# A change to a kernel

A Trainium2 kernel in raw Bass. Each change is traced through the code before it is run; then its result is given, and at the end why.

## The inputs

From the reference program:

~~~python
kernel_name = 'mk_decoder_postln_d1_seqx_r8_b4d205'
~~~

The reference program's inputs, by name, type and shape:

~~~text
x: float32 [32, 64, 128]
ctx_1024: float32 [32, 64, 128]
L0_attn_Wqkv: float32 [384, 128]
L0_attn_Wout: float32 [128, 128]
L0_xattn_Wq: float32 [128, 128]
L0_xattn_bq: float32 [128]
L0_xattn_Wk: float32 [128, 128]
L0_xattn_bk: float32 [128]
L0_xattn_Wv: float32 [128, 128]
L0_xattn_bv: float32 [128]
L0_xattn_Wo: float32 [128, 128]
L0_xattn_bo: float32 [128]
L0_ffn_Wr: float32 [128, 8]
L0_ffn_W1: float32 [8, 128, 512]
L0_ffn_b1: float32 [8, 512]
L0_ffn_W2: float32 [8, 512, 128]
L0_ffn_b2: float32 [8, 128]
~~~

## The kernel

This version passes the check below. Parts that the changes do not touch are left out, as marked.

~~~python
from contextlib import ExitStack
import concourse.bass as bass
from concourse import mybir
import numpy as np
F32 = mybir.dt.float32
ALU = mybir.AluOpType
ACT = mybir.ActivationFunctionType
AX = mybir.AxisListType
P = 128
BATCH, SEQ, D = 32, 64, 128
PAIRS = BATCH // 2
HEADS, DH = 16, 8
SCALE = 1.0 / float(np.sqrt(DH))
SOFTMAX_EPS = 1e-6
CLIP_FLOOR = float(np.exp(-50.0))
LN_EPS = 1e-5
E = 8
FF = 512
FJ = FF // P
# ... lines 20 to 22 left out
ESLOT = PAIRS * PSLOT
DSLOT = E * PSLOT
BSLOT = E * CAP
A, B = 0, 1
def need(eng, sem, count):
    if isinstance(count, int) and count <= 0:
        return
    eng.wait_ge(sem, count)
def capped(n):
    return min(n, PAIRS) if isinstance(n, int) else n
def peeled(eng, count, body, first=1):
    for m in range(first):
        body(m)
    with eng.Fori(first, count) as m:
        body(m)
# ... lines 38 to 45 stand in the diff
        run(i)
    for i in range(PAIRS, PAIRS + 3):
        run(i)
def decoder_kernel(nc, t_in, out):
    with ExitStack() as ctx:
        def sb(name, shape):
            return ctx.enter_context(nc.sbuf_tensor(name, shape, F32))
        def sem(name):
            return ctx.enter_context(nc.semaphore(name))
        def sem2(name):
            return [sem(name + "_self"), sem(name + "_cross")]
        xT = sb("xT", [P, PAIRS * P])
        cT = sb("cT", [P, PAIRS * P])
        xnat = sb("xnat", [P, PAIRS, D])
        x1b_all = sb("x1b_all", [P, PAIRS, D])
        x2_all = sb("x2_all", [P, PAIRS, D])
        logits = sb("logits", [P, PAIRS, E])
        ident = sb("ident", [P, P])
        hmask = sb("hmask", [P, 4, SEQ])
        before = sb("before", [P, P])
        rank = sb("rank", [P, E])
        slotno = sb("slotno", [P, PSLOT])
# ... lines 68 to 75 stand in the diff
        bv_cols = sb("bv_cols", [P, P])
        bo_all = sb("bo_all", [P, D])
        wr = sb("wr", [P, E])
# ... lines 79 to 96 stand in the diff
        VE = [sb(f"VE{n}", [P, 1]) for n in (A, B)]
        RS = [sb(f"RS{n}", [P, 1]) for n in (A, B)]
        XN = [sb(f"XN{n}", [P, D]) for n in (A, B)]
        x2T = sb("x2T", [P, P])
        rmax = sb("rmax", [P, PAIRS])
# ... lines 102 to 110 left out
        x2s = [sb(f"x2s{n}", [P, D]) for n in range(2)]
# ... lines 112 to 114 left out
        w2 = [sb(f"w2_{n}", [P, FJ, D]) for n in range(2)]
        HT = [sb(f"HT{n}", [P, FJ, ESLOT]) for n in range(2)]
        yg_in = [sb(f"yg_in{n}", [P, 4, BSLOT]) for n in range(2)]
        yg = [sb(f"yg{n}", [P, 4, P]) for n in range(2)]
        res = [sb(f"res{n}", [P, D]) for n in range(2)]
        bank = [ctx.enter_context(nc.psum_tensor(f"bank{n}", [P, 512], F32)) for n in range(8)]
        S_bank = [bank[0], bank[1]]
        PT_bank = [bank[2], bank[3]]
        QV_bank = bank[4]
        K_bank = bank[5]
        O_bank = bank[6]
# ... lines 126 to 140 stand in the diff
        ye_done = [sem("ye_done0"), sem("ye_done1")]
        h_done, h_ready_act, h_ready_dve = sem("h_done"), sem("h_ready_act"), sem("h_ready_dve")
        y_ready = [sem("yexp_ready0"), sem("yexp_ready1")]
        x2s_ready = [sem("x2s_ready0"), sem("x2s_ready1")]
        d_done = [sem("d_done0"), sem("d_done1")]
        buf_ready = [sem("buf_ready0"), sem("buf_ready1")]
        ygin_ready = [sem("ygin_ready0"), sem("ygin_ready1")]
        ygt_done = [sem("ygt_done0"), sem("ygt_done1")]
        yg_ready = [sem("yg_ready0"), sem("yg_ready1")]
        c_done = [sem("c_done0"), sem("c_done1")]
        fr_ready, fst, fmv = [sem("fr0"), sem("fr1")], [sem("fst0"), sem("fst1")], [sem("fmv0"), sem("fmv1")]
        fve, frs, res_ready = [sem("fve0"), sem("fve1")], [sem("frs0"), sem("frs1")], [sem("res0"), sem("res1")]
        router, rz_ready, rexp_ready = sem("router"), sem("rz_ready"), sem("rexp_ready")
        chosen_ready, pos_done, disp_ready, gdisp_ready = sem("chosen_ready"), sem("pos_done"), sem("disp_ready"), sem("gdisp_ready")
# ... lines 155 to 161 stand in the diff
            def load(dst, name, s, view=None):
                src = t_in[name] if view is None else view
                sp.dma_start(dst, src).then_inc(s, 16)
                return 1
            half = PAIRS * P // 8
            n = load(xT[:, 0:half], "xT", first_in, t_in["xT"][:, 0:half])
            n += load(wq[A][:], "wq_self", first_in) + load(wk[A][:], "wk_self", first_in)
# ... lines 169 to 179 stand in the diff
            def weights(e, k):
                sp.dma_start(w1[k][:], t_in["w1"][bass.ds(e, 1)].rearrange("o c f -> c (o f)")).then_inc(w_in[k], 16)
                sp.dma_start(w2[k][:], t_in["w2"][bass.ds(e, 1)].rearrange("o (j p) c -> p (o j) c", p=P)).then_inc(w_in[k], 16)
            weights(0, 0)
            weights(1, 1)
# ... lines 185 to 188 left out
            with sp.Fori(0, PAIRS // 2) as m:
                for k in range(2):
                    sp.wait_ge(res_ready[k], m + 1)
                    sp.dma_start(out[bass.ds(2 * m + k, 1)].rearrange("o t c -> t (o c)"), res[k][:]).then_inc(out_done, 16)
            sp.wait_ge(out_done, 16 * PAIRS)
        @block.gpsimd
        def _(pool):
            for n in (A, B):
# ... lines 197 to 210 stand in the diff
                need(pool, k_done[n], u)
                src = xt_view[n][:, bass.ds(u, 1)].rearrange("p o b k -> p (o b) k")
                nc.gpsimd.tensor_copy(xs[n][:], src.unsqueeze(2).broadcast_to([P, 2, 2, SEQ])).then_inc(xs_ready[n], 1)
# ... lines 214 to 235 stand in the diff
                nc.gpsimd.tensor_copy(x2s[k][:], x2_all[:, bass.ds(p, 1)].rearrange("p o c -> p (o c)"))\
                    .then_inc(x2s_ready[k], 1)
            for k in range(2):
                copy_x2(k, k)
            with pool.Fori(1, PAIRS // 2) as m:
# ... lines 241 to 248 left out
            def copy_yg(p, k):
                d = yg_in[k][:].rearrange("p n (e s) -> p n e s", s=CAP)
                for b in range(2):
                    nc.gpsimd.tensor_copy(d[:, b], yv[:, bass.ds(p, 1), b].rearrange("p o e s -> p (o e) s"))
                    last = nc.gpsimd.tensor_copy(d[:, 2 + b], gv[:, bass.ds(p, 1), b].rearrange("p o e s -> p (o e) s"))
                last.then_inc(ygin_ready[k], 1)
# ... lines 255 to 267 left out
        def _(act):
            def spread_queries(n, u):
                need(act, qv_done[n], u + 1)
                need(act, s_done[n], 2 * u)
                for g in range(4):
                    r = slice(32 * g, 32 * g + 32)
                    src = QV_bank[r, 0:P].rearrange("p (b q) -> p b q", b=2)
                    if n == A:
                        last = nc.scalar.activation(QZ[n][r, :, g], src, ACT.Copy)
                    else:
                        last = nc.scalar.activation(QZ[n][r, :, g], src, ACT.Identity, bias=bias[r, 0:1])
# ... lines 279 to 289 stand in the diff
                nc.scalar.activation(PZ[n][:, b], PZ[n][:, b], ACT.Exp, scale=SCALE).then_inc(p_ready[n], 1)
            def turned_probs(n, u, b):
                need(act, t_done[n], 2 * u + b + 1)
# ... lines 293 to 303 stand in the diff
                    need(act, qv_done[B], u)
                    nc.scalar.activation(x1T[:].rearrange("p b q -> p (b q)"), Y_bank[:, P:2 * P], ACT.Copy)\
                        .then_inc(xt_ready[n], 1)
                else:
                    need(act, lg_done, u)
                    nc.scalar.activation(x2T[:], Y_bank[:, P:2 * P], ACT.Copy).then_inc(xt_ready[n], 1)
            def keep_logits(u):
                need(act, lg_done, u + 1)
                nc.scalar.activation(logits[:, bass.ds(u, 1)].rearrange("p o e -> p (o e)"), Y_bank[:, 2 * P:2 * P + E],
# ... lines 313 to 343 stand in the diff
            bufv = buf[:].rearrange("p e (u s) -> p u e s", s=PSLOT)
            with act.Fori(0, PAIRS // 2) as m:
                act.wait_ge(d_done[0], m + 1)
                nc.scalar.activation(bufv[:, bass.ds(2 * m, 1)].rearrange("p o e s -> p (o e) s"),
                                     bank[0][:, 0:DSLOT].rearrange("p (e s) -> p e s", s=PSLOT), ACT.Copy).then_inc(buf_ready[0], 1)
            def hidden(e, k, j, m):
                act.wait_ge(h_done, FJ * e + j + 1)
                if not isinstance(m, int) or m > 0:
                    act.wait_ge(ye_done[k], m)
                nc.scalar.activation(HT[k][:, j], bank[j][:, 0:ESLOT], ACT.Relu,
                                     bias=b1[:, bass.ds(e, 1), j]).then_inc(h_ready_act, 1)
            def experts(m):
                for k in range(2):
# ... lines 357 to 362 left out
                    nc.scalar.activation(yexp[:, bass.ds(2 * m, 1)].rearrange("p o s -> p (o s)"), bank[4][:, 0:ESLOT],
                                         ACT.Identity, bias=b2[:, bass.ds(2 * m, 1)]).then_inc(y_ready[0], 1)
# ... lines 365 to 367 left out
            def keep_turned(m):
                for k in range(2):
                    act.wait_ge(ygt_done[k], m + 1)
                    need(act, c_done[k], m)
                    nc.scalar.activation(yg[k][0:BSLOT].rearrange("p n c -> p (n c)"), bank[k][0:BSLOT, :], ACT.Copy)\
                        .then_inc(yg_ready[k], 1)
            peeled(act, PAIRS // 2, keep_turned)
        @block.tensor
        def _(pe):
# ... lines 377 to 405 stand in the diff
                need(pe, km_ready[n], u + 1)
                need(pe, z_ready[n], 2 * u + b)
                for gp in range(2):
                    last = mm(S_bank[n][:, 256 * gp:256 * gp + 256], QZ[n][:, b, 2 * gp:2 * gp + 2], KM[n][:, b],
# ... lines 410 to 416 stand in the diff
                last.then_inc(t_done[n], 1)
# ... lines 418 to 525 stand in the diff
            pe.wait_ge(bo_ready, 1)
            pipeline(pe, iteration)
            pe.wait_ge(chosen_ready, 1)
            mm(bank[6][:, 0:PAIRS * E], before[:], chosen[:].rearrange("p u e -> p (u e)"), start=True, stop=True)\
                .then_inc(pos_done, 1)
            pe.wait_ge(disp_ready, 1)
            def dispatch(m):
                for k in range(2):
                    need(pe, x2s_ready[k], m + 1)
                    need(pe, buf_ready[k], m)
                    mm(bank[k][:, 0:DSLOT], x2s[k][:], disp[:, bass.ds(2 * m + k, 1)].rearrange("p o e s -> p (o e s)"),
# ... lines 537 to 547 left out
            def down(e, k, m):
# ... lines 549 to 552 left out
                for j in range(FJ):
                    last = mm(bank[4 + k][:, 0:ESLOT], w2[k][:, j], HT[k][:, j], start=(j == 0), stop=(j == FJ - 1))
                last.then_inc(ye_done[k], 1)
# ... lines 556 to 567 left out
            def turn_pair(k, m):
# ... lines 569 to 571 left out
                for n in range(4):
                    last = nc.tensor.transpose(bank[k][0:BSLOT, P * n:P * n + P], yg_in[k][:, n], ident[:])
                last.then_inc(ygt_done[k], 1)
            def combine(k, m):
                pe.wait_ge(yg_ready[k], m + 1)
                need(pe, fr_ready[k], m)
                for b in range(2):
                    last = mm(bank[6 + k][:, 0:D], yg[k][0:BSLOT, 2 + b], yg[k][0:BSLOT, b], start=(b == 0), stop=(b == 1))
                last.then_inc(c_done[k], 1)
# ... lines 581 to 592 left out
        def _(dve):
            V = nc.vector
            def mask_keys(n, u):
                need(dve, k_done[n], u + 1)
                need(dve, s_done[n], 2 * u)
                src = K_bank[:, 0:P].rearrange("p (b k) -> p b k", b=2)
                if n == A:
                    V.tensor_tensor(KM[n][:], src.unsqueeze(2).broadcast_to([P, 2, 4, SEQ]), headed(hmask[:], 2), ALU.mult)\
                        .then_inc(km_ready[n], 1)
                else:
                    for b in range(2):
                        last = V.scalar_tensor_tensor(KM[n][:, b], headed(src[:, b], 4), bias[:, 1:2], hmask[:],
                                                      ALU.add, ALU.mult)
                    last.then_inc(km_ready[n], 1)
            def row_max(n, u, b):
                need(dve, s_done[n], 2 * u + b + 1)
                V.tensor_reduce(MX[n][:, b], S_bank[n][:].rearrange("p (h k) -> p h k", k=SEQ), AX.X, ALU.max)\
                    .then_inc(mx_ready[n], 1)
            def less_max(n, u, b):
                need(dve, mx_ready[n], 2 * u + b + 1)
# ... lines 613 to 639 stand in the diff
                    x = xnat[:, bass.ds(u, 1)]
                else:
                    need(dve, x1b_ready, u + 1)
                    x = x1b_all[:, bass.ds(u, 1)]
                V.tensor_tensor(R[n][:], Y_bank[:, 0:D], x.rearrange("p o c -> p (o c)"), ALU.add).then_inc(r_ready[n], 1)
                need(dve, r_ready[n], u + 1)
                V.bn_stats(ST[n][:], R[n][:]).then_inc(st_ready[n], 1)
                dve.wait_ge(rest_in, 16 * REST)
                need(dve, st_ready[n], u + 1)
                V.bn_aggr(MV[n][:], ST[n][:]).then_inc(mv_ready[n], 1)
                need(dve, mv_ready[n], u + 1)
                V.tensor_scalar(VE[n][:], MV[n][:, 1:2], LN_EPS, None, ALU.add).then_inc(ve_ready[n], 1)
            def layer_norm(n, u):
                need(dve, rs_ready[n], u + 1)
                need(dve, xt_done[n], u)
                need(dve, x1b_ready if n == A else x2_kept, u)
                V.tensor_scalar(XN[n][:], R[n][:], MV[n][:, 0:1], RS[n][:], ALU.subtract, ALU.mult)\
                    .then_inc(xn_ready[n], 1)
# ... lines 658 to 696 stand in the diff
                count[0] += 1
                ins.then_inc(router, 1)
                dve.wait_ge(router, count[0])
            wide = lambda t: t[:].unsqueeze(2).broadcast_to([P, PAIRS, E])
            dve.wait_ge(lg_ready, PAIRS)
            then(V.tensor_reduce(rmax[:], logits[:], AX.X, ALU.max))
            V.tensor_tensor(rz[:], logits[:], wide(rmax), ALU.subtract).then_inc(rz_ready, 1)
            dve.wait_ge(rexp_ready, 1)
            then(V.tensor_reduce(rmax[:], prob[:], AX.X, ALU.add))
            then(V.reciprocal(rmax[:], rmax[:]))
            then(V.tensor_tensor(prob[:], prob[:], wide(rmax), ALU.mult))
            left = prob
            for k in range(TOPK):
                then(V.tensor_reduce(rmax[:], left[:], AX.X, ALU.max))
                then(V.tensor_tensor(cand[:], left[:], wide(rmax), ALU.is_equal))
# ... lines 712 to 718 left out
            V.tensor_tensor(chosen[:], pick[0][:], pick[1][:], ALU.add).then_inc(chosen_ready, 1)
# ... lines 720 to 724 left out
            V.tensor_tensor(disp[:].rearrange("p u e s -> p (u e) s"), headed(slotno[:], PAIRS * E),
                            flat(place).unsqueeze(2).broadcast_to([P, PAIRS * E, PSLOT]), ALU.is_equal).then_inc(disp_ready, 1)
# ... lines 727 to 732 left out
            V.tensor_tensor(gdisp[:].rearrange("p u e s -> p (u e) s"), disp[:].rearrange("p u e s -> p (u e) s"),
                            flat(gate).unsqueeze(2).broadcast_to([P, PAIRS * E, PSLOT]), ALU.mult).then_inc(gdisp_ready, 1)
# ... lines 735 to 745 left out
            def odd_result(m):
                dve.wait_ge(ye_done[1], m + 1)
                V.tensor_scalar(yexp[:, bass.ds(2 * m + 1, 1)].rearrange("p o s -> p (o s)"), bank[5][:, 0:ESLOT],
                                b2[:, bass.ds(2 * m + 1, 1)], None, ALU.add).then_inc(y_ready[1], 1)
# ... lines 750 to 753 left out
            def sum_stats(k, m):
                dve.wait_ge(c_done[k], m + 1)
                need(dve, res_ready[k], m)
                V.tensor_tensor(R[k][:], bank[6 + k][:, 0:D], x2_all[:, bass.ds(2 * m + k, 1)].rearrange("p o c -> p (o c)"),
                                ALU.add).then_inc(fr_ready[k], 1)
                dve.wait_ge(fr_ready[k], m + 1)
                V.bn_stats(ST[k][:], R[k][:]).then_inc(fst[k], 1)
                dve.wait_ge(rest_in, 16 * REST)
                dve.wait_ge(fst[k], m + 1)
                V.bn_aggr(MV[k][:], ST[k][:]).then_inc(fmv[k], 1)
                dve.wait_ge(fmv[k], m + 1)
                V.tensor_scalar(VE[k][:], MV[k][:, 1:2], LN_EPS, None, ALU.add).then_inc(fve[k], 1)
            def finish(m):
                for k in range(2):
                    sum_stats(k, m)
                for k in range(2):
                    dve.wait_ge(frs[k], m + 1)
                    need(dve, out_done, 32 * m)
                    V.tensor_scalar(res[k][:], R[k][:], MV[k][:, 0:1], RS[k][:], ALU.subtract, ALU.mult)\
                        .then_inc(res_ready[k], 1)
            peeled(dve, PAIRS // 2, finish)
FIRST = 6
REST = 17
def kernel(x, ctx_1024, L0_attn_Wqkv, L0_attn_Wout, L0_xattn_Wq, L0_xattn_bq, L0_xattn_Wk, L0_xattn_bk, L0_xattn_Wv,
           L0_xattn_bv, L0_xattn_Wo, L0_xattn_bo, L0_ffn_Wr, L0_ffn_W1, L0_ffn_b1, L0_ffn_W2, L0_ffn_b2):
# ... lines 779 to 787 stand in the diff
    tok, batch = row % SEQ, row // SEQ
    hh = (row // DH) % 4
    f = np.float32
    slot = np.where(batch[:, None, None] == np.arange(2)[None, :, None], np.arange(CAP)[None, None, :], -2)
    arrays = {
        "xT": c(x.reshape(PAIRS * P, D).T),
# ... lines 794 to 803 stand in the diff
        "w1": c(np.asarray(L0_ffn_W1)), "w2": c(np.asarray(L0_ffn_W2)),
        "b1": c(np.asarray(L0_ffn_b1).reshape(E, FJ, P).transpose(2, 0, 1)),
# ... lines 806 to 811 stand in the diff
    }
    nc = bacc.Bacc("TRN2", target_bir_lowering=False, num_devices=1)
    t_in = {k: nc.dram_tensor(f"in_{k}", v.shape, F32, kind="ExternalInput").ap() for k, v in arrays.items()}
    out = nc.dram_tensor("out", (PAIRS, P, D), F32, kind="ExternalOutput").ap()
    decoder_kernel(nc, t_in, out)
    r = run_bass_kernel_spmd(nc, [{f"in_{k}": v for k, v in arrays.items()}], core_ids=[0])
    return r.results[0]["out"].reshape(BATCH, SEQ, D)
~~~

## The check

Each version is built for the chip and then run in the instruction-level simulator with its race detector on. The run must end, and the outputs must be finite and agree with the reference within bounds. A version can fail by a data race, a semaphore race, a deadlock, NaN or inf, wrong values, a read of memory that it has not written, or a refusal by the build. The simulator fills memory that was never written with NaN and refuses most reads of bytes that still belong to an earlier tile.

## Change 1, to the kernel above

~~~diff
--- before.py
+++ after.py
@@ -38,8 +38,7 @@
 def pipeline(eng, iteration):
     def run(i):
         live = lambda u: not isinstance(u, int) or 0 <= u < PAIRS
-        units = (i, i - 2, i - 1, i - 3)
-        iteration(*[u if live(u) else None for u in units])
+        iteration(*[u if live(u) else None for u in (i, i - 1, i - 2, i - 3)])
     for i in range(4):
         run(i)
     with eng.Fori(4, PAIRS) as i:
@@ -68,8 +67,8 @@
         wq = [sb("wq_self", [P, D]), sb("wq_cross", [P, D])]
         wk = [sb("wk_self", [P, D]), sb("wk_cross", [P, D])]
         wv = [sb("wv_self", [P, D]), sb("wv_cross", [P, D])]
-        wo = [sb("wo_self", [P, 2, D]), sb("wo_cross", [P, 2, D])]
-        wo_full = sb("wo_full", [P, D])
+        wo = [sb("wo_self", [P, D]), sb("wo_cross", [P, D])]
+        ones_sel = sb("ones_sel", [P, 2, 32])
         bias = sb("bias", [P, 4])
         bo_row = sb("bo_row", [1, D])
         ones_row = sb("ones_row", [1, P])
@@ -79,18 +78,18 @@
         b1 = sb("b1", [P, E, FJ])
         b2 = sb("b2", [P, E])
         mhalf = sb("mhalf", [P, 1])
+        floor = sb("floor", [P, 1])
         xs = [sb(f"xs{n}", [P, 2, 2, SEQ]) for n in (A, B)]
         x1T = sb("x1T", [P, 2, SEQ])
         QZ = [sb(f"QZ{n}", [P, 2, 4, SEQ]) for n in (A, B)]
         KM = [sb(f"KM{n}", [P, 2, 4, SEQ]) for n in (A, B)]
-        VB = [sb(f"VB{n}", [P, 2, 2, 2, 2, 18]) for n in (A, B)]
+        VB = [sb(f"VB{n}", [P, 8, 96]) for n in (A, B)]
         MX = [sb(f"MX{n}", [P, 2, 8]) for n in (A, B)]
         PZ = [sb(f"PZ{n}", [P, 2, 8, SEQ]) for n in (A, B)]
         PT = [sb(f"PT{n}", [P, 2, 4, P]) for n in (A, B)]
-        DEN = [sb(f"DEN{n}", [P, 8, 2]) for n in (A, B)]
-        REC = [sb(f"REC{n}", [P, 8, 2]) for n in (A, B)]
-        ON = [sb(f"ON{n}", [P, 8, 2, 8]) for n in (A, B)]
-        OT = [sb(f"OT{n}", [P, 2, SEQ]) for n in (A, B)]
+        DEN = sb("DEN", [P, P])
+        REC = [sb(f"REC{n}", [P, P]) for n in (A, B)]
+        ON = [sb(f"ON{n}", [P, P]) for n in (A, B)]
         R = [sb(f"R{n}", [P, D]) for n in (A, B)]
         ST = [sb(f"ST{n}", [P, 6]) for n in (A, B)]
         MV = [sb(f"MV{n}", [P, 2]) for n in (A, B)]
@@ -126,15 +125,15 @@
         Y_bank = bank[7]
         first_in, rest_in, out_done = sem("first_in"), sem("rest_in"), sem("out_done")
         w_in = [sem("w_in0"), sem("w_in1")]
-        zero_ready, ones_ready, bv_ready = sem("zero_ready"), sem("ones_ready"), sem("bv_ready")
+        zero_ready, bv_ready = sem("zero_ready"), sem("bv_ready")
         bo_sum, bo_ready = sem("bo_sum"), sem("bo_ready")
         xs_ready = sem2("xs_ready")
         qv_done, k_done = sem2("qv_done"), sem2("k_done")
         qz_ready, vb_ready, km_ready = sem2("qz_ready"), sem2("vb_ready"), sem2("km_ready")
         s_done, mx_ready, z_ready, p_ready = sem2("s_done"), sem2("mx_ready"), sem2("z_ready"), sem2("p_ready")
+        clip_ready = sem("clip_ready")
         t_done, pt_ready, pv_done = sem2("t_done"), sem2("pt_ready"), sem2("pv_done")
-        den_ready, rec_ready, on_ready = sem2("den_ready"), sem2("rec_ready"), sem2("on_ready")
-        ot_done, ot_ready, y_done = sem2("ot_done"), sem2("ot_ready"), sem2("y_done")
+        den_ready, rec_ready, on_ready, y_done = sem("den_ready"), sem2("rec_ready"), sem2("on_ready"), sem2("y_done")
         r_ready, st_ready, mv_ready, ve_ready = sem2("r_ready"), sem2("st_ready"), sem2("mv_ready"), sem2("ve_ready")
         rs_ready, xn_ready, xt_done, xt_ready = sem2("rs_ready"), sem2("xn_ready"), sem2("xt_done"), sem2("xt_ready")
         x1b_ready, x2_kept, lg_done, lg_ready = sem("x1b_ready"), sem("x2_kept"), sem("lg_done"), sem("lg_ready")
@@ -155,7 +154,6 @@
         def headed(ap, n):
             return ap.unsqueeze(1).broadcast_to([ap.shape[0], n, *ap.shape[1:]])
         xt_view = [t[:, :].rearrange("p (u b k) -> p u b k", b=2, k=SEQ) for t in (xT, cT)]
-        O_view = O_bank[:, 0:288].rearrange("p (n g h d) -> p n g h d", n=8, g=2, h=2)
         block = ctx.enter_context(nc.Block())
         @block.sync
         def _(sp):
@@ -169,11 +167,11 @@
             n += load(wv[A][:], "wv_self", first_in) + load(hmask[:], "hmask", first_in)
             n += load(ident[:], "ident", first_in)
             assert n == FIRST
-            n = load(wo[A][:], "wo_self", rest_in) + load(xnat[:], "xnat", rest_in)
+            n = load(wo[A][:], "wo_self", rest_in) + load(ones_sel[:], "ones_sel", rest_in) + load(xnat[:], "xnat", rest_in)
             n += load(xT[:, half:], "xT", rest_in, t_in["xT"][:, half:])
             n += load(cT[:], "cT", rest_in)
             for dst, name in ((wq[B], "wq_cross"), (wk[B], "wk_cross"), (wv[B], "wv_cross"), (wo[B], "wo_cross"),
-                              (wo_full, "wo_full"), (bias, "bias"), (bo_row, "bo_row"), (wr, "wr"), (b1, "b1"),
+                              (bias, "bias"), (bo_row, "bo_row"), (wr, "wr"), (b1, "b1"),
                               (b2, "b2"), (before, "before"), (rank, "rank"), (slotno, "slotno")):
                 n += load(dst[:], name, rest_in)
             assert n == REST
@@ -197,14 +195,9 @@
                 nc.gpsimd.memset(QZ[n][:], 0.0)
                 nc.gpsimd.memset(VB[n][:], 0.0)
             nc.gpsimd.memset(mhalf[:], -0.5)
+            nc.gpsimd.memset(floor[:], CLIP_FLOOR)
             nc.gpsimd.memset(ones_row[:], 1.0).then_inc(zero_ready, 1)
             pool.wait_ge(zero_ready, 1)
-            for hl in range(2):
-                for n in (A, B):
-                    ones = VB[n][:].rearrange("p b g l h (e j) -> p (b g l h) e j", e=2)
-                    last = nc.gpsimd.memset(ones[64 * hl:64 * hl + 64, :, hl, DH:DH + 1], 1.0)
-                last.then_inc(ones_ready, 1)
-                pool.wait_ge(ones_ready, hl + 1)
             pool.wait_ge(rest_in, 16 * REST)
             nc.gpsimd.tensor_copy(bv_cols[:], bias[:, 2:3].broadcast_to([P, P])).then_inc(bv_ready, 1)
             def stage(n, u):
@@ -214,22 +207,35 @@
             def power(n, u):
                 need(pool, ve_ready[n], u + 1)
                 nc.gpsimd.tensor_tensor(RS[n][:], VE[n][:], mhalf[:], ALU.pow).then_inc(rs_ready[n], 1)
-            def iteration(ha, hb, ta, tb):
-                if ha is not None:
-                    stage(A, ha)
-                if hb is not None:
-                    stage(B, hb)
-                if ta is not None:
-                    power(A, ta)
-                    need(pool, bo_ready, 1) if isinstance(ta, int) else None
-                    need(pool, xn_ready[A], ta + 1)
-                    nc.gpsimd.tensor_tensor(x1b_all[:, bass.ds(ta, 1)].rearrange("p o c -> p (o c)"), XN[A][:],
-                                            bo_all[:], ALU.add).then_inc(x1b_ready, 1)
-                if tb is not None:
-                    power(B, tb)
-                    need(pool, xn_ready[B], tb + 1)
-                    nc.gpsimd.tensor_copy(x2_all[:, bass.ds(tb, 1)].rearrange("p o c -> p (o c)"), XN[B][:])\
-                        .then_inc(x2_kept, 1)
+            def clip(u, b):
+                need(pool, p_ready[A], 2 * u + b + 1)
+                half = PZ[A][:, b].rearrange("p h k -> p (h k)")
+                nc.gpsimd.tensor_tensor(half, half, floor[:].broadcast_to([P, 4 * P]), ALU.max).then_inc(clip_ready, 1)
+            def keep_x1(u):
+                need(pool, xn_ready[A], u + 1)
+                if isinstance(u, int):
+                    pool.wait_ge(bo_ready, 1)
+                nc.gpsimd.tensor_tensor(x1b_all[:, bass.ds(u, 1)].rearrange("p o c -> p (o c)"), XN[A][:],
+                                        bo_all[:], ALU.add).then_inc(x1b_ready, 1)
+            def keep_x2(u):
+                need(pool, xn_ready[B], u + 1)
+                nc.gpsimd.tensor_copy(x2_all[:, bass.ds(u, 1)].rearrange("p o c -> p (o c)"), XN[B][:])\
+                    .then_inc(x2_kept, 1)
+            def iteration(u0, u1, u2, u3):
+                if u2 is not None:
+                    stage(B, u2)
+                    power(A, u2)
+                if u0 is not None:
+                    stage(A, u0)
+                if u1 is not None:
+                    clip(u1, 0)
+                if u2 is not None:
+                    keep_x1(u2)
+                if u1 is not None:
+                    clip(u1, 1)
+                if u3 is not None:
+                    power(B, u3)
+                    keep_x2(u3)
             pipeline(pool, iteration)
             pool.wait_ge(x2_kept, PAIRS)
             def copy_x2(p, k):
@@ -279,11 +285,11 @@
                 last.then_inc(qz_ready[n], 1)
             def spread_values(n, u):
                 need(act, pv_done[n], 2 * u)
-                src = QV_bank[:, P:3 * P].rearrange("p (m h d) -> p m h d", h=2, d=DH)
-                dst = VB[n][:].rearrange("p b g l h (e j) -> p (b g l h) e j", e=2)
+                src = QV_bank[:, P:3 * P].rearrange("p (m g h d) -> p m g h d", g=2, h=2, d=DH)
+                dst = VB[n][:].rearrange("p m (h j) -> p m h j", h=2)
                 for hl in range(2):
                     r = slice(64 * hl, 64 * hl + 64)
-                    last = nc.scalar.activation(dst[r, :, hl, 0:DH], src[r, :, hl], ACT.Copy)
+                    last = nc.scalar.activation(dst[r, :, :, DH * hl:DH * hl + DH], src[r, :, :, hl], ACT.Copy)
                 last.then_inc(vb_ready[n], 1)
             def exponentials(n, u, b):
                 need(act, z_ready[n], 2 * u + b + 1)
@@ -293,11 +299,6 @@
                 need(act, pv_done[n], 2 * u + b - 1)
                 nc.scalar.activation(PT[n][:, b].rearrange("p m q -> p (m q)"), PT_bank[n][:], ACT.Copy)\
                     .then_inc(pt_ready[n], 1)
-            def turned_heads(n, u):
-                need(act, ot_done[n], u + 1)
-                need(act, y_done[n], u)
-                nc.scalar.activation(OT[n][:].rearrange("p g q -> p (g q)"), K_bank[:, P:2 * P], ACT.Copy)\
-                    .then_inc(ot_ready[n], 1)
             def turned_x(n, u):
                 need(act, xt_done[n], u + 1)
                 if n == A:
@@ -313,31 +314,33 @@
                                      ACT.Copy).then_inc(lg_ready, 1)
             act.wait_ge(first_in, 16 * FIRST)
             act.wait_ge(zero_ready, 1)
-            act.wait_ge(ones_ready, 2)
-            def iteration(ha, hb, ta, tb):
-                if ha is not None:
-                    spread_queries(A, ha)
-                    spread_values(A, ha)
-                if hb is not None:
-                    if isinstance(hb, int) and hb == 0:
+            def iteration(u0, u1, u2, u3):
+                if u1 is not None:
+                    exponentials(A, u1, 0)
+                    exponentials(A, u1, 1)
+                if u2 is not None:
+                    turned_x(A, u2)
+                    if isinstance(u2, int) and u2 == 0:
                         act.wait_ge(rest_in, 16 * REST)
-                    spread_queries(B, hb)
-                    spread_values(B, hb)
-                if ta is not None:
-                    turned_heads(A, ta)
-                if tb is not None:
-                    turned_heads(B, tb)
-                for b in range(2):
-                    if ha is not None:
-                        exponentials(A, ha, b)
-                    if hb is not None:
-                        exponentials(B, hb, b)
-                        turned_probs(B, hb, b)
-                if ta is not None:
-                    turned_x(A, ta)
-                if tb is not None:
-                    turned_x(B, tb)
-                    keep_logits(tb)
+                    spread_queries(B, u2)
+                    spread_values(B, u2)
+                if u1 is not None:
+                    turned_probs(A, u1, 0)
+                if u2 is not None:
+                    exponentials(B, u2, 0)
+                if u1 is not None:
+                    turned_probs(A, u1, 1)
+                if u2 is not None:
+                    exponentials(B, u2, 1)
+                if u0 is not None:
+                    spread_queries(A, u0)
+                    spread_values(A, u0)
+                if u2 is not None:
+                    turned_probs(B, u2, 0)
+                    turned_probs(B, u2, 1)
+                if u3 is not None:
+                    turned_x(B, u3)
+                    keep_logits(u3)
             pipeline(act, iteration)
             act.wait_ge(rz_ready, 1)
             nc.scalar.activation(prob[:], rz[:], ACT.Exp).then_inc(rexp_ready, 1)
@@ -377,29 +380,17 @@
             mm = nc.tensor.matmul
             def project(n, u):
                 need(pe, xs_ready[n], u + 1)
-                if n == A:
-                    need(pe, vb_ready[A], u)
-                    need(pe, vb_ready[B], u - 2)
-                    q_src = xs[A][:, :, 0]
-                else:
-                    need(pe, vb_ready[A], capped(u + 3))
-                    need(pe, vb_ready[B], u)
+                def bank_read(ready):
+                    need(pe, ready[A], u if n == A else capped(u + 2))
+                    need(pe, ready[B], u - 1 if n == A else u)
+                if n == B:
                     need(pe, xt_ready[A], u + 1)
-                    q_src = x1T[:]
-                mm(QV_bank[:, 0:P], wq[n][:], q_src, start=True, stop=True)
+                bank_read(vb_ready)
+                mm(QV_bank[:, 0:P], wq[n][:], xs[A][:, :, 0] if n == A else x1T[:], start=True, stop=True)
                 for b in range(2):
                     last = mm(QV_bank[:, P * (b + 1):P * (b + 2)], xs[n][:, b], wv[n][:], start=True, stop=True)
                 last.then_inc(qv_done[n], 1)
-                if n == A:
-                    need(pe, km_ready[A], u)
-                    need(pe, km_ready[B], u - 2)
-                    need(pe, ot_ready[A], u - 1)
-                    need(pe, ot_ready[B], u - 3)
-                else:
-                    need(pe, km_ready[A], capped(u + 3))
-                    need(pe, km_ready[B], u)
-                    need(pe, ot_ready[A], u + 1)
-                    need(pe, ot_ready[B], u - 1)
+                bank_read(km_ready)
                 mm(K_bank[:, 0:P], wk[n][:], xs[n][:, :, 0], start=True, stop=True).then_inc(k_done[n], 1)
             def scores(n, u, b):
                 need(pe, qz_ready[n], u + 1)
@@ -410,7 +401,7 @@
                               start=True, stop=True)
                 last.then_inc(s_done[n], 1)
             def turn_probs(n, u, b):
-                need(pe, p_ready[n], 2 * u + b + 1)
+                need(pe, clip_ready if n == A else p_ready[B], 2 * u + b + 1)
                 need(pe, pt_ready[n], 2 * u + b)
                 for m in range(4):
                     last = nc.tensor.transpose(PT_bank[n][:, P * m:P * m + P], PZ[n][:, b, 2 * m:2 * m + 2].rearrange("p h k -> p (h k)"), ident[:])
@@ -418,108 +409,74 @@
             def weigh_values(n, u, b):
                 need(pe, pt_ready[n], 2 * u + b + 1)
                 need(pe, vb_ready[n], u + 1)
-                if n == A:
-                    need(pe, on_ready[A], u)
-                    need(pe, on_ready[B], u - 2)
-                else:
-                    need(pe, on_ready[A], capped(u + 3))
-                    need(pe, on_ready[B], u)
-                for gp in range(2):
+                need(pe, on_ready[A], u if n == A else capped(u + 2))
+                need(pe, on_ready[B], u - 1 if n == A else u)
+                for col, sums in ((0, False), (P, True)):
                     for hp in range(2):
-                        c = 36 * (4 * b + 2 * gp + hp)
-                        last = mm(O_bank[:, c:c + 36], PT[n][:, b, 2 * gp + hp], VB[n][:, b, gp, :, hp],
-                                  start=True, stop=True)
+                        for g in range(4):
+                            w = ones_sel[:, hp] if sums else VB[n][:, 4 * b + g, 32 * hp:32 * hp + 32]
+                            q = SEQ * (g % 2)
+                            last = mm(O_bank[32 * g:32 * g + 32, col + SEQ * b:col + SEQ * b + SEQ], w,
+                                      PT[n][:, b, 2 * (g // 2) + hp, q:q + SEQ], start=(hp == 0), stop=(hp == 1))
                 last.then_inc(pv_done[n], 1)
-            def turn_heads(n, u):
+            def project_out(n, u):
                 need(pe, on_ready[n], u + 1)
                 if n == A:
-                    need(pe, km_ready[A], capped(u + 2))
-                    need(pe, km_ready[B], u)
-                    need(pe, ot_ready[A], u)
-                    need(pe, ot_ready[B], u - 2)
-                else:
-                    need(pe, km_ready[A], capped(u + 4))
-                    need(pe, km_ready[B], capped(u + 2))
-                    need(pe, ot_ready[A], capped(u + 3))
-                    need(pe, ot_ready[B], u)
-                nc.tensor.transpose(K_bank[:, P:2 * P], ON[n][:].rearrange("p m h d -> p (m h d)"), ident[:])\
-                    .then_inc(ot_done[n], 1)
-            def project_out(n, u):
-                pe.wait_ge(rest_in, 16 * REST)
-                need(pe, ot_ready[n], u + 1)
-                if n == A:
-                    need(pe, lg_ready, u - 2)
+                    need(pe, lg_ready, u - 1)
                     need(pe, xt_ready[A], u)
                 else:
-                    need(pe, r_ready[A], capped(u + 3))
                     need(pe, xt_ready[A], capped(u + 2))
                     need(pe, lg_ready, u)
-                for b in range(2):
-                    r = slice(64 * b, 64 * b + 64)
-                    for g in range(2):
-                        last = mm(Y_bank[r, 0:D], OT[n][r, g], wo[n][r, g], start=(g == 0), stop=(g == 1))
-                last.then_inc(y_done[n], 1)
+                mm(Y_bank[:, 0:D], ON[n][:], wo[n][:], start=True, stop=True).then_inc(y_done[n], 1)
             def turn_x(n, u):
                 need(pe, xn_ready[n], u + 1)
-                if n == A:
-                    need(pe, r_ready[B], u - 1)
-                    need(pe, lg_ready, u - 2)
-                else:
-                    need(pe, xt_ready[A], capped(u + 3))
                 nc.tensor.transpose(Y_bank[:, P:2 * P], XN[n][:], ident[:]).then_inc(xt_done[n], 1)
             def route(u):
                 need(pe, xt_ready[B], u + 1)
                 mm(Y_bank[:, 2 * P:2 * P + E], x2T[:], wr[:], start=True, stop=True).then_inc(lg_done, 1)
             pe.wait_ge(first_in, 16 * FIRST)
-            def iteration(ha, hb, ta, tb):
-                if ha is not None:
-                    project(A, ha)
-                if hb is not None:
-                    project(B, hb)
-                if ha is not None:
-                    scores(A, ha, 0)
-                if ta is not None:
-                    if isinstance(ta, int) and ta == 0:
-                        pe.wait_ge(rest_in, 16 * REST)
-                    turn_heads(A, ta)
-                if hb is not None:
-                    scores(B, hb, 0)
-                if tb is not None:
-                    turn_heads(B, tb)
-                if ha is not None:
-                    scores(A, ha, 1)
-                if ta is not None:
-                    project_out(A, ta)
-                if ha is not None:
-                    turn_probs(A, ha, 0)
-                if hb is not None:
-                    scores(B, hb, 1)
-                if tb is not None:
-                    project_out(B, tb)
-                if hb is not None:
-                    turn_probs(B, hb, 0)
-                if ha is not None:
-                    weigh_values(A, ha, 0)
-                    turn_probs(A, ha, 1)
-                if ta is not None:
-                    turn_x(A, ta)
-                if hb is not None:
-                    turn_probs(B, hb, 1)
-                if ha is not None:
-                    weigh_values(A, ha, 1)
-                if tb is not None:
-                    turn_x(B, tb)
-                if hb is not None:
-                    weigh_values(B, hb, 0)
-                if tb is not None:
-                    route(tb)
-                if hb is not None:
-                    weigh_values(B, hb, 1)
+            def iteration(u0, u1, u2, u3):
+                if u1 is not None:
+                    scores(A, u1, 0)
+                if u2 is not None:
+                    project_out(A, u2)
+                if u3 is not None:
+                    weigh_values(B, u3, 0)
+                if u1 is not None:
+                    scores(A, u1, 1)
+                if u3 is not None:
+                    weigh_values(B, u3, 1)
+                if u2 is not None:
+                    turn_x(A, u2)
+                    project(B, u2)
+                if u1 is not None:
+                    turn_probs(A, u1, 0)
+                if u2 is not None:
+                    scores(B, u2, 0)
+                if u1 is not None:
+                    turn_probs(A, u1, 1)
+                    weigh_values(A, u1, 0)
+                if u3 is not None:
+                    project_out(B, u3)
+                if u2 is not None:
+                    scores(B, u2, 1)
+                if u1 is not None:
+                    weigh_values(A, u1, 1)
+                if u0 is not None:
+                    project(A, u0)
+                if u3 is not None:
+                    turn_x(B, u3)
+                if u2 is not None:
+                    turn_probs(B, u2, 0)
+                if u3 is not None:
+                    route(u3)
+                if u2 is not None:
+                    turn_probs(B, u2, 1)
             def bias_out():
                 pe.wait_ge(rest_in, 16 * REST)
                 pe.wait_ge(bv_ready, 1)
                 pe.wait_ge(zero_ready, 1)
-                mm(Y_bank[:, 3 * P:4 * P], bv_cols[:], wo_full[:], start=True, stop=False)
+                mm(Y_bank[:, 3 * P:4 * P], bv_cols[:], wo[B][:], start=True, stop=False)
                 mm(Y_bank[:, 3 * P:4 * P], ones_row[:], bo_row[:], start=False, stop=True).then_inc(bo_sum, 1)
             pe.wait_ge(zero_ready, 1)
             bias_out()
@@ -613,27 +570,17 @@
                 need(dve, t_done[n], 2 * u + b - 1)
                 V.tensor_tensor(PZ[n][:, b], S_bank[n][:].rearrange("p (h k) -> p h k", k=SEQ),
                                 MX[n][:, b].unsqueeze(2).broadcast_to([P, 8, SEQ]), ALU.subtract).then_inc(z_ready[n], 1)
-            def turned_probs(n, u, b):
-                need(dve, t_done[n], 2 * u + b + 1)
-                need(dve, pv_done[n], 2 * u + b - 1)
-                V.tensor_scalar(PT[n][:, b].rearrange("p m q -> p (m q)"), PT_bank[n][:], CLIP_FLOOR, None, ALU.max)\
-                    .then_inc(pt_ready[n], 1)
             def normalise(n, u):
                 need(dve, pv_done[n], 2 * u + 2)
-                need(dve, ot_done[n], u)
-                for g in range(2):
-                    r = slice(64 * g, 64 * g + 64)
-                    den = O_view[r, :, g, :, DH]
-                    last = V.tensor_scalar(DEN[n][r], den, SOFTMAX_EPS if n == A else 0.0, None, ALU.add)
-                last.then_inc(den_ready[n], 1)
-                need(dve, den_ready[n], u + 1)
-                V.reciprocal(REC[n][:], DEN[n][:]).then_inc(rec_ready[n], 1)
+                den = O_bank[:, P:2 * P]
+                if n == A:
+                    V.tensor_scalar(DEN[:], den, SOFTMAX_EPS, None, ALU.add).then_inc(den_ready, 1)
+                    need(dve, den_ready, u + 1)
+                    den = DEN[:]
+                V.reciprocal(REC[n][:], den).then_inc(rec_ready[n], 1)
                 need(dve, rec_ready[n], u + 1)
-                for g in range(2):
-                    r = slice(64 * g, 64 * g + 64)
-                    last = V.tensor_tensor(ON[n][r], O_view[r, :, g, :, 0:DH],
-                                           REC[n][r].unsqueeze(3).broadcast_to([64, 8, 2, DH]), ALU.mult)
-                last.then_inc(on_ready[n], 1)
+                need(dve, y_done[n], u)
+                V.tensor_tensor(ON[n][:], O_bank[:, 0:P], REC[n][:], ALU.mult).then_inc(on_ready[n], 1)
             def residual(n, u):
                 need(dve, y_done[n], u + 1)
                 if n == A:
@@ -658,39 +605,34 @@
             dve.wait_ge(first_in, 16 * FIRST)
             dve.wait_ge(bo_sum, 1)
             V.tensor_copy(bo_all[:], Y_bank[:, 3 * P:4 * P]).then_inc(bo_ready, 1)
-            def iteration(ha, hb, ta, tb):
-                if ha is not None:
-                    mask_keys(A, ha)
-                if hb is not None:
-                    mask_keys(B, hb)
-                if ha is not None:
-                    row_max(A, ha, 0)
-                    less_max(A, ha, 0)
-                if hb is not None:
-                    row_max(B, hb, 0)
-                    less_max(B, hb, 0)
-                if ha is not None:
-                    row_max(A, ha, 1)
-                    less_max(A, ha, 1)
-                if ta is not None:
-                    residual(A, ta)
-                if ha is not None:
-                    turned_probs(A, ha, 0)
-                if hb is not None:
-                    row_max(B, hb, 1)
-                    less_max(B, hb, 1)
-                if ta is not None:
-                    layer_norm(A, ta)
-                if tb is not None:
-                    residual(B, tb)
-                if ha is not None:
-                    turned_probs(A, ha, 1)
-                if tb is not None:
-                    layer_norm(B, tb)
-                if ha is not None:
-                    normalise(A, ha)
-                if hb is not None:
-                    normalise(B, hb)
+            def iteration(u0, u1, u2, u3):
+                if u1 is not None:
+                    row_max(A, u1, 0)
+                    less_max(A, u1, 0)
+                if u2 is not None:
+                    residual(A, u2)
+                if u1 is not None:
+                    row_max(A, u1, 1)
+                    less_max(A, u1, 1)
+                if u2 is not None:
+                    layer_norm(A, u2)
+                if u3 is not None:
+                    normalise(B, u3)
+                if u2 is not None:
+                    mask_keys(B, u2)
+                    row_max(B, u2, 0)
+                    less_max(B, u2, 0)
+                if u3 is not None:
+                    residual(B, u3)
+                if u2 is not None:
+                    row_max(B, u2, 1)
+                    less_max(B, u2, 1)
+                if u3 is not None:
+                    layer_norm(B, u3)
+                if u1 is not None:
+                    normalise(A, u1)
+                if u0 is not None:
+                    mask_keys(A, u0)
             pipeline(dve, iteration)
             count = [0]
             def then(ins):
@@ -779,9 +721,6 @@
     import concourse.bacc as bacc
     from concourse.bass_utils import run_bass_kernel_spmd
     c = np.ascontiguousarray
-    def by_group(w):
-        t = np.asarray(w).T.reshape(2, 2, 32, D).transpose(0, 2, 1, 3).reshape(64, 2, D)
-        return c(np.concatenate([t, t], axis=0))
     x, ctx_1024 = np.asarray(x), np.asarray(ctx_1024)
     wqkv = np.asarray(L0_attn_Wqkv).T
     row = np.arange(P)
@@ -794,10 +733,9 @@
         "cT": c(ctx_1024.reshape(PAIRS * P, D).T),
         "xnat": c(x.reshape(PAIRS, P, D).transpose(1, 0, 2)),
         "wq_self": c(wqkv[:, 0:D]), "wk_self": c(wqkv[:, D:2 * D]), "wv_self": c(wqkv[:, 2 * D:3 * D]),
-        "wo_self": by_group(L0_attn_Wout),
+        "wo_self": c(np.asarray(L0_attn_Wout).T),
         "wq_cross": c(np.asarray(L0_xattn_Wq).T), "wk_cross": c(np.asarray(L0_xattn_Wk).T),
-        "wv_cross": c(np.asarray(L0_xattn_Wv).T), "wo_cross": by_group(L0_xattn_Wo),
-        "wo_full": c(np.asarray(L0_xattn_Wo).T),
+        "wv_cross": c(np.asarray(L0_xattn_Wv).T), "wo_cross": c(np.asarray(L0_xattn_Wo).T),
         "bias": c(np.stack([np.asarray(b) for b in (L0_xattn_bq, L0_xattn_bk, L0_xattn_bv, L0_xattn_bo)], axis=1)),
         "bo_row": c(np.asarray(L0_xattn_bo)[None, :]),
         "wr": c(np.asarray(L0_ffn_Wr)),
@@ -806,6 +744,8 @@
         "b2": c(np.asarray(L0_ffn_b2).T),
         "ident": np.eye(P, dtype=f),
         "hmask": c(np.broadcast_to((hh[:, None, None] == np.arange(4)[None, :, None]), (P, 4, SEQ)).astype(f)),
+        "ones_sel": c(np.broadcast_to((np.arange(4)[None, None, :, None] == 2 * np.arange(2)[None, :, None, None]
+                                       + batch[:, None, None, None]), (P, 2, 4, DH)).reshape(P, 2, 32).astype(f)),
         "before": ((tok[:, None] < tok[None, :]) & (batch[:, None] == batch[None, :])).astype(f),
         "rank": c(np.broadcast_to(E - np.arange(E), (P, E)).astype(f)),
         "slotno": c(slot.reshape(P, PSLOT).astype(f)),
~~~

### Trace

1. Hunks in order.
- `pipeline`: the units become (i, i-1, i-2, i-3).
- Weights: `wo` is [P, D], `wo_full` goes, `ones_sel` [P, 2, 32] comes.
- SBUF: `floor` is new; `VB` becomes [P, 8, 96]; `DEN` (single), `REC`, `ON` become [P, P]; `OT` goes.
- Semaphores: `ones_ready`, `ot_done`, `ot_ready` go; `clip_ready` comes; `den_ready` is single.
- Sync loads: `ones_sel` in, `wo_full` out.
- Pool: ones memsets go, `clip` on `PZ[A]` comes, new order.
- ACT: `spread_values` layout, `turned_heads` gone, `turned_probs` for both A and B, new order.
- PE: waits of `project`, `turn_probs`, `weigh_values` (O_bank columns 0:256), `project_out` (Y_bank), new order.
- DVE: `turned_probs` gone, `normalise` rewritten, new order.
- Host: `wo_*` arrays and `ones_sel`.

2. Load counts. FIRST: xT half, wq, wk, wv, hmask, ident = 6. REST: 3 + 1 + 1 + 4 + 8 (bias, bo_row, wr, b1, b2, before, rank, slotno) = 17. Both asserts hold.

3. Space. `VB` grows from 288 to 768 floats, twice (+3840 B). `wo` and `wo_full` give back 1536 B, `OT` 1024 B; `DEN`, `REC`, `ones_sel` and `floor` add under 2 KiB. Net growth is a few KiB; some declarations are left out, so no total is formed.

4. Do the `VB` windows match the heads? `dst` splits 96 as h=2, j=48, so values sit at columns 0-15 and 48-63. The window `32 * hp:32 * hp + 32` gives values in local columns 0-15 for hp=0 and 16-31 for hp=1. The rest is zero from the memset, ordered by `zero_ready`. The output partition is 32g + 16hp + 8hl + d, which is the channel. `ones_sel` is 1 where the eight-wide column block equals 2*hp + row//64, the same position. Layout agrees, and `ON` as stationary operand with `Wout.T` gives [token, D].

5. Does a `start` in O_bank destroy a partial sum? For one quadrant g the order is hp=0 with start, then hp=1 without, with only other quadrants between. The Trainium skill's PSUM page says clearing covers the bank on the written quadrants only. The later start for column P finds the earlier pair complete. Closed.

6. O_bank reuse. `weigh_values(B, u3)` wants `on_ready[A]` at u3+2; the last A writer was unit i-2 = u3+1, count u3+2. `weigh_values(A, u1)` wants `on_ready[B]` at u1-1; B's unit u1-2 gives exactly that. At i = PAIRS+2, `capped` yields PAIRS. In `normalise`, `DEN` is written by A only, and `need(dve, rec_ready[n], u + 1)` orders its reader before the next write. `ON` waits for `y_done`.

7. QV and K banks. `project(B, u2)` wants A counts of u2+2; the preceding A projection is unit i-1 = u2+1. `project(A, u0)` wants B at u0-1, the B unit u0-2 projected earlier in the same trip. These close for both `vb_ready` and `km_ready`.

8. `PZ` and `PT`. `clip` waits `p_ready[A]`, and PE's A transposes wait `clip_ready` at 2u+b+1. `less_max` waits `t_done` at 2u+b-1, so it follows the clip too. `PT` half b is overwritten only after `pv_done` 2u+b-1, its previous reader. `floor` is written before `zero_ready`, which Pool itself waits.

9. Y_bank. `project_out(A, u2)` asks `lg_ready` at u2-1; the previous trip routed unit u2-2, count u2-1. `project_out(B, u3)` asks `xt_ready[A]` at u3+2 = u2+1, supplied this trip. No access overlap appears.

10. Can the queues meet in a cycle? Trip i=2 first (u0=2, u1=1, u2=0, u3 none). PE ends with `turn_probs(B, 0, 0)` and `turn_probs(B, 0, 1)`. The second waits `pt_ready[B]` at 1, which ACT's `turned_probs(B, 0, 0)` supplies. ACT then runs `turned_probs(B, 0, 1)` after `t_done[B]` = 2. No `route` exists yet, so this stretch drains.

11. Trip i=3: u0=3, u1=2, u2=1, u3=0. PE's tail is:
`turn_x(B, u3)`, `turn_probs(B, u2, 0)`, `route(u3)`, `turn_probs(B, u2, 1)`.
ACT's tail is:
`turned_probs(B, u2, 0)`, `turned_probs(B, u2, 1)`, `turned_x(B, u3)`, `keep_logits(u3)`.
After `turn_probs(B, 1, 0)`, `t_done[B]` is 2 + 1 = 3. ACT copies that half (`need(act, t_done[n], 2 * u + b + 1)` = 3) and raises `pt_ready[B]` to 3.
PE now reaches `route(0)`, whose line is `need(pe, xt_ready[B], u + 1)`, a wait for 1. The only increment of `xt_ready[B]` is in ACT's `turned_x(B, ...)`, so the value is 0.
ACT meanwhile stands at `turned_probs(B, 1, 1)`, waiting for `t_done[B]` >= 2*1 + 1 + 1 = 4. The value is 3, and the fourth increment belongs to PE's `turn_probs(B, 1, 1)`, queued after `route(0)`.

12. Could either wait be passed? Both queues take their waits in program order. The Trainium skill's TensorE page allows only weight loads to be pulled ahead; matmuls and transposes stay in order, and a sequencer wait stops the stream. No other engine increments `xt_ready[B]` or `t_done[B]`. `need` skips only integer counts of 0 or less; 1 and 4 are kept. The cycle is closed: PE needs ACT's `turned_x(B, 0)`, ACT needs PE's `turn_probs(B, 1, 1)`.

13. Did the old order have it? There `turned_probs(B, hb, 1)` also preceded `turned_x(B, tb)` on ACT, but PE issued `turn_probs(B, hb, 1)` before `route(tb)`. The new PE order inverts exactly this pair.

14. Weighing. Buffers, bank reuse, counts and layouts close on printed lines. The cycle at i=3 is independent of timing, so it comes on every schedule, before any output. The forecast is that PE and ACT stop there and the other engines then starve.

Verdict before the run: it deadlocks (chance of passing: 3 in 100).

### Result

The version was refused by the build.

~~~text
AssertionError: tensor_tensor on nc.gpsimd: max with in0 dt.float32, in1 dt.float32 and out dt.float32 has no Pool-engine datapath: with a floating-point out the Pool engine runs only pow, or add, subtract and mult on floating-point inputs (neuron-cc: NCC_IBIR766 "the Pool engine only supports pow/add/subtract/mult for float TensorTensor", or NCC_IXCG966 / NCC_IXCG083 when in0 is a 32- or 64-bit integer); use nc.vector.tensor_tensor
  line 43, in pipeline: run(i)
  line 41, in run: iteration(*[u if live(u) else None for u in (i, i - 1, i - 2, i - 3)])
  line 231, in iteration: clip(u1, 0)
  line 213, in clip: nc.gpsimd.tensor_tensor(half, half, floor[:].broadcast_to([P, 4 * P]), ALU.max).then_inc(clip_ready, 1)
~~~

## Trying a fix

The message refuses `max` on `nc.gpsimd.tensor_tensor` with float32 inputs and output. Pool has only pow, add, subtract and mult there, and lines 231 and 213 lead to the new `clip`. As a float `tensor_tensor` the floor therefore needs another engine. DVE already used `tensor_scalar` with `ALU.max`. Flooring the shifted scores at log(CLIP_FLOOR)/SCALE before `Exp` gives the same floor, since exp is monotonic, and keeps it on `PZ[A]` ahead of the transpose without a new wait between engines. Clipping `PZ[A]` after `Exp` on DVE, ahead of the transpose, would add one.

The build stopped before the second fault, found in trace step 11: `route(u3)` stands before `turn_probs(B, u2, 1)` on PE, while ACT needs that transpose's `t_done[B]` before `turned_x(B, u3)`. Swapping those two PE calls supplies it.

~~~diff
--- before.py
+++ after.py
@@ -79,5 +79,4 @@
         b2 = sb("b2", [P, E])
         mhalf = sb("mhalf", [P, 1])
-        floor = sb("floor", [P, 1])
         xs = [sb(f"xs{n}", [P, 2, 2, SEQ]) for n in (A, B)]
         x1T = sb("x1T", [P, 2, SEQ])
@@ -196,5 +195,4 @@
                 nc.gpsimd.memset(VB[n][:], 0.0)
             nc.gpsimd.memset(mhalf[:], -0.5)
-            nc.gpsimd.memset(floor[:], CLIP_FLOOR)
             nc.gpsimd.memset(ones_row[:], 1.0).then_inc(zero_ready, 1)
             pool.wait_ge(zero_ready, 1)
@@ -208,8 +206,4 @@
                 need(pool, ve_ready[n], u + 1)
                 nc.gpsimd.tensor_tensor(RS[n][:], VE[n][:], mhalf[:], ALU.pow).then_inc(rs_ready[n], 1)
-            def clip(u, b):
-                need(pool, p_ready[A], 2 * u + b + 1)
-                half = PZ[A][:, b].rearrange("p h k -> p (h k)")
-                nc.gpsimd.tensor_tensor(half, half, floor[:].broadcast_to([P, 4 * P]), ALU.max).then_inc(clip_ready, 1)
             def keep_x1(u):
                 need(pool, xn_ready[A], u + 1)
@@ -228,10 +222,6 @@
                 if u0 is not None:
                     stage(A, u0)
-                if u1 is not None:
-                    clip(u1, 0)
                 if u2 is not None:
                     keep_x1(u2)
-                if u1 is not None:
-                    clip(u1, 1)
                 if u3 is not None:
                     power(B, u3)
@@ -402,5 +392,5 @@
                 last.then_inc(s_done[n], 1)
             def turn_probs(n, u, b):
-                need(pe, clip_ready if n == A else p_ready[B], 2 * u + b + 1)
+                need(pe, p_ready[n], 2 * u + b + 1)
                 need(pe, pt_ready[n], 2 * u + b)
                 for m in range(4):
@@ -469,8 +459,7 @@
                 if u2 is not None:
                     turn_probs(B, u2, 0)
+                    turn_probs(B, u2, 1)
                 if u3 is not None:
                     route(u3)
-                if u2 is not None:
-                    turn_probs(B, u2, 1)
             def bias_out():
                 pe.wait_ge(rest_in, 16 * REST)
@@ -570,5 +559,10 @@
                 need(dve, t_done[n], 2 * u + b - 1)
                 V.tensor_tensor(PZ[n][:, b], S_bank[n][:].rearrange("p (h k) -> p h k", k=SEQ),
-                                MX[n][:, b].unsqueeze(2).broadcast_to([P, 8, SEQ]), ALU.subtract).then_inc(z_ready[n], 1)
+                                MX[n][:, b].unsqueeze(2).broadcast_to([P, 8, SEQ]), ALU.subtract)\
+                    .then_inc(clip_ready if n == A else z_ready[B], 1)
+                if n == A:
+                    need(dve, clip_ready, 2 * u + b + 1)
+                    half = PZ[A][:, b].rearrange("p h k -> p (h k)")
+                    V.tensor_scalar(half, half, float(np.log(CLIP_FLOOR)) / SCALE, None, ALU.max).then_inc(z_ready[A], 1)
             def normalise(n, u):
                 need(dve, pv_done[n], 2 * u + 2)
~~~

No Pool `max` remains. `clip_ready` orders DVE's subtraction before its in-place floor, and `z_ready[A]` still rises once per half, now after the floor, so ACT and PE keep their counts. With both B transposes ahead of `route`, ACT reaches `turned_x(B, u3)`; a walk through one steady trip closes on all four queues. The remaining risk is a further refusal or a race resting on left-out lines, since the failed build never got past Pool. Chance of passing: 83 in 100.

The patched version passed the check.

The run confirms that the patched version builds, ends without a race and agrees with the reference; it was not run on a chip. The float max is gone from Pool, so the fault is cured. Given up is Pool's share of the clip: DVE now floors `PZ[A]` before `Exp`, with one more wait on itself. No run tested the swap of `route(u3)` and `turn_probs(B, u2, 1)` alone.

## Why change 1 failed

The rule that decides the case comes from the build's message: an ALU operation that is legal on the Vector engine need not be legal in a floating-point `tensor_tensor` on Pool.

Before the change the floor was a Vector instruction, `V.tensor_scalar(PT[n][:, b]..., CLIP_FLOOR, None, ALU.max)`. Pool's printed `tensor_tensor` calls used `ALU.pow` and `ALU.add`, which it accepts.

The refusal comes while the program is being built: trip i=1 is the first with a live `u1`, namely 0. No order of waits can help an instruction that cannot be emitted.

On a chip. The build refuses this version, so no program exists and nothing reaches a chip.

The trace in hindsight. Step 8 missed the fault. The orderings it names hold, but it tested `clip` only for its ordering through `p_ready[A]`, `clip_ready`, `t_done` and `zero_ready`, and never asked whether Pool can run the operation. The printed calls beside it use `ALU.pow` and `ALU.add`, while the max being replaced was a `V.tensor_scalar`; that difference called for a check of the operation against the engine.

Step 14 then took the cycle of steps 11 to 13 as the outcome and predicted a stop at i=3. A build refusal comes before any trip runs.

That cycle was not run in the failing version. Its counts recheck: `route(0)` needs `xt_ready[B]` at 1, while `turned_probs(B, 1, 1)` needs `t_done[B]` at 4 with 3 reached. The patched version does not have it: `turn_probs(B, u2, 1)` now precedes `route(u3)`.

To carry over. When a change moves an elementwise operation to Pool as a floating-point `tensor_tensor`, check the ALU operation against what Pool accepts (pow, add, subtract, mult, by the message) before tracing its semaphores.
